# A change to a kernel

A Trainium2 kernel in raw Bass. Each change is traced through the code before it is run; then its result is given, and at the end why.

## The inputs

From the reference program:

~~~python
kernel_name = 'mk_prb_d1_jaxref_r4_42e5b3'
~~~

The reference program's inputs, by name, type and shape:

~~~text
L0_attn_x: float32 [8, 512, 256]
L0_attn_in_proj_w: float32 [512, 256]
L0_attn_in_proj_b: float32 [512]
L0_attn_conv_w: float32 [256, 1, 4]
L0_attn_conv_b: float32 [256]
L0_attn_bc_w: float32 [32, 256]
L0_attn_bc_b: float32 [32]
L0_attn_dt_w: float32 [256, 256]
L0_attn_dt_b: float32 [256]
L0_attn_A_log: float32 [256, 16]
L0_attn_D: float32 [256]
L0_attn_out_w: float32 [256, 256]
L0_attn_out_b: float32 [256]
L0_attn_ln_g: float32 [256]
L0_attn_ln_b: float32 [256]
L0_ffn_rw1: float32 [256, 256]
L0_ffn_rb1: float32 [256]
L0_ffn_rw2: float32 [256, 8]
L0_ffn_rb2: float32 [8]
L0_ffn_we1: float32 [8, 256, 1024]
L0_ffn_be1: float32 [8, 1024]
L0_ffn_we2: float32 [8, 1024, 256]
L0_ffn_be2: float32 [8, 256]
~~~

## The kernel

This version passes the check below. Parts that the changes do not touch are left out, as marked.

~~~python
from contextlib import ExitStack
import concourse.bass as bass
from concourse import mybir
from concourse.alu_op_type import AluOpType as ALU
ACT = mybir.ActivationFunctionType
AX = mybir.AxisListType
F32 = mybir.dt.float32
BF16 = mybir.dt.bfloat16
I32 = mybir.dt.int32
P = 128
B, L, D = 8, 512, 256
KD = D // P
NST, TAPS = 16, 4
E, H, TOPK = 8, 1024, 2
KH = H // P
TOK = B * L
TT = TOK // P
TB = L // P
EPS = 1e-5
MT = TOPK * TOK // P + E - 1
STEPS = 9
assert STEPS * B - 1 == MT
MC = MT + 3
# ... lines 24 to 26 left out
W_IN, W_BC, W_DT, W_OUT, NW = 0, 512, 608, 864, 1120
K_ID, K_IOTA, K_J, K_128, K_RST, K_TOK, K_PAD, NK = 0, 128, 256, 256 + MC, 288 + MC, 544 + MC, 576 + MC, 577 + MC
def held(eng, value):
    return value if isinstance(value, int) else eng.to_reg(value)
def build(nc, x, cols, rows, wmix, wroute, brows, we1, we2, consts, constb, out):
    ctx = ExitStack()
    with ctx:
        def sb(name, shape, dt=F32):
            return ctx.enter_context(nc.sbuf_tensor(name, shape, dt))
        def sem(name):
            return ctx.enter_context(nc.semaphore(name))
        psum = {n: ctx.enter_context(nc.psum_tensor("ps_" + n, [P, 512], F32))
                for n in ("up0", "up1", "tr0", "tr1", "yx", "bb", "bc", "fr")}
        xn_d = nc.dram_tensor("xn_scratch", [TOK, D], F32, kind="Internal").ap()
        xnt_d = nc.dram_tensor("xnt_scratch", [B * P, KD * L], F32, kind="Internal").ap()
        w1 = sb("w1", [P, E, KD, H])
        w2 = sb("w2", [P, E, KH, D])
# ... lines 44 to 53 left out
        te_i = sb("te_i", [P, MC], I32)
        gid = sb("gid", [P, MC], I32)
        sid = sb("sid", [P, MC], I32)
        wslot = sb("wslot", [P, MC])
        gcur = sb("gcur", [P, 1], I32)
        scur = sb("scur", [P, 1], I32)
        stat = sb("stat", [P, TB, 6])
        mv = sb("mv", [P, TB, 2])
        rstd = sb("rstd", [P, TB])
        ring = sb("ring", [P, 2, KD, L])
# ... lines 64 to 71 stand in the diff
        y = sb("y", [P, KD, L])
        xtok = sb("xtok", [P, TB, D])
        xg = sb("xg", [P, D])
        xgt = sb("xgt", [P, KD, P])
        th = sb("th", [P, H])
        ht = sb("ht", [P, KH, P])
        yo = sb("yo", [P, D])
        rt_i = sb("rt_i", [P, TB], I32)
        scrap = sb("scrap", [P, 1])
        rt_t = sb("rt_t", [P, TB])
        RSQ = 12
        def rsqrt(dve, res, var, ti, tf, done, c):
            dve.tensor_scalar(var, var, EPS, None, ALU.add).then_inc(done, 1)
            dve.wait_ge(done, c + 1)
            dve.tensor_single_scalar(ti, var.bitcast(I32), 1, ALU.logical_shift_right).then_inc(done, 1)
            dve.wait_ge(done, c + 2)
            dve.tensor_scalar(res.bitcast(I32), ti, -1.0, float(0x5F3759DF), ALU.mult, ALU.add).then_inc(done, 1)
            for step in range(3):
                dve.wait_ge(done, c + 3 + 3 * step)
                dve.tensor_tensor(tf, res, res, ALU.mult).then_inc(done, 1)
                dve.wait_ge(done, c + 4 + 3 * step)
                dve.scalar_tensor_tensor(tf, tf, -0.5, var, ALU.mult, ALU.mult).then_inc(done, 1)
                dve.wait_ge(done, c + 5 + 3 * step)
                dve.scalar_tensor_tensor(res, tf, 1.5, res, ALU.add, ALU.mult).then_inc(done, 1)
            dve.wait_ge(done, c + RSQ)
        s_const = sem("s_const")
        s_w = sem("s_w")
        def flat(a):
# ... lines 100 to 114 stand in the diff
        rv = [gs, dtt]
        rt = y
        wr = th[:, 0:KD * 264].rearrange("p (k n) -> p k n", k=KD)
        logit = xtok[:, 0, :].rearrange("p (t e) -> p t e", e=E)
        x_v = x.rearrange("(b j p) d -> b p j d", p=P, j=TB)
        xn_v = xn_d.rearrange("(b j p) d -> b p j d", p=P, j=TB)
        out_v = out.rearrange("(b j p) d -> b p j d", p=P, j=TB)
        we1_v = we1.rearrange("e (k p) h -> e p k h", p=P)
        xnt_v = xnt_d.rearrange("(b p) (k l) -> b p k l", p=P, k=KD)
        s_l2 = sem("s_l2")
        nslot_big = xtok[:, :, :].rearrange("p j f -> p (j f)")[:, 0:E * MC]
# ... lines 126 to 135 left out
        s_k2 = sem("s_k2")
# ... lines 137 to 147 left out
        s_const2 = sem("s_const2")
        s_scaled = sem("s_scaled")
        with nc.Block() as block:
            @block.sync
            def _(sync):
                for piece in range(XP):
                    n = TT // XP
                    sync.dma_start(xall[:, piece * n:(piece + 1) * n, :],
                                   x.rearrange("(t p) d -> p t d", p=P)[:, piece * n:(piece + 1) * n, :]
                                   ).then_inc(s_x[piece], 16)
                def store(h, q):
                    sync.wait_ge(s_xn, h * 8 + 4 * q + 4)
                    sync.dma_start(xn_v[h * 2 + q], xnb[q]).then_inc(s_xnw[q], 16)
                    sync.wait_ge(s_xt, h * 4 + 2 * q + 2)
                    sync.dma_start(xnt_v[h * 2 + q], xtb[q]).then_inc(s_xtw[q], 16)
                    sync.dma_start(w1[:, bass.ds(h * 2 + q, 1), :, :], we1_v[h * 2 + q]).then_inc(s_w, 16)
                with sync.Fori(0, B // 2) as i:
                    for q in range(2):
                        store(i, q)
                for q in range(2):
                    sync.wait_ge(s_xnw[q], 16 * B // 2)
                    sync.wait_ge(s_xtw[q], 16 * B // 2)
            @block.gpsimd
            def _(pool):
                for r in range(3):
                    pool.dma_start(spare[32 * r:32 * r + 32, :], brows).then_inc(s_brow, 16)
                pool.wait_ge(s_brow, 48)
                n = [0]
                def link(ins):
                    n[0] += 1
                    ins.then_inc(s_pb, 1)
                    pool.wait_ge(s_pb, n[0])
                for part, (st_, lo, hi) in enumerate(((stage0, 0, H), (stage1, H, BW))):
                    bp = bpart[:, lo:hi]
                    link(pool.tensor_copy(bp, st_))
                    link(pool.tensor_tensor(st_, st_, bp, ALU.subtract))
                    link(pool.tensor_copy(bp[32:64, :], st_[32:64, :]))
                    link(pool.tensor_copy(bp[64:96, :], st_[64:96, :]))
                    pool.tensor_tensor(bp[64:96, :], st_[64:96, :], bp[64:96, :], ALU.subtract).then_inc(s_brd, 1)
                    pool.wait_ge(s_brd, part + 1)
                with pool.Fori(0, B // 2) as i:
                    for q in range(2):
                        n = i * 2 + q
                        xa = xall[:, bass.ts(n, TB), :]
                        normed, summed = held(pool, n * 4 + 4), held(pool, n * 2 + 1)
                        pool.wait_ge(s_const2, 48)
                        pool.wait_ge(s_xn, normed)
                        pool.tensor_tensor(xa, xa, xnb[q], ALU.add).then_inc(s_res, 1)
                        pool.wait_ge(s_const2, 48)
                        pool.wait_ge(s_res, summed)
                        pool.tensor_tensor(xa, xa, rowb[:, 0:D].unsqueeze(1).to_broadcast([P, TB, D]),
                                           ALU.add).then_inc(s_res, 1)
                        pool.wait_ge(s_res, n * 2 + 2)
                        pool.dma_start(out_v[n], xa).then_inc(s_acc, 16)
                pool.wait_ge(s_acc, 16 * B)
# ... lines 203 to 246 left out
            def _(pe):
                def turn(h, q):
                    pe.wait_ge(s_xn, h * 8 + 4 * q + 4)
                    pe.wait_ge(s_xt, h * 4 + 2 * q)
                    for k in range(KD):
                        ps = psum[f"up{k}"]
                        for j in range(TB):
                            mm = pe.transpose(ps[:, j * P:(j + 1) * P], xnb[q][:, j, k * P:(k + 1) * P], ident[:, :])
                        mm.then_inc(s_tr, 1)
                def route(h, q):
                    pe.wait_ge(s_xt, h * 4 + 2 * q + 2)
                    pe.wait_ge(s_rv, h * 4 + 2 * q)
                    for m in range(KD):
                        for k in range(KD):
                            mm = pe.matmul(psum[f"tr{m}"][:, :], wr[:, k, m * P:(m + 1) * P], xtb[q][:, k, :],
                                           start=(k == 0), stop=(k == KD - 1))
                        mm.then_inc(s_rm, 1)
                def logits(h, q):
                    pe.wait_ge(s_rs2, h * 4 + 2 * q + 2)
                    pe.wait_ge(s_lg, h * 2 + q)
                    for j in range(TB):
                        for k in range(KD):
                            mm = pe.matmul(psum["yx"][:, j * E:(j + 1) * E], rv[q][:, k, j * P:(j + 1) * P],
                                           wr[:, k, 256:264], start=(k == 0), stop=(k == KD - 1))
                    mm.then_inc(s_lg2, 1)
                pe.wait_ge(s_const, 64)
                turn(0, 0)
                turn(0, 1)
                route(0, 0)
                pe.wait_ge(s_scaled, 3)
                with pe.Fori(0, B // 2 - 1) as i:
                    turn(i + 1, 0)
                    route(i, 1)
                    logits(i, 0)
                    turn(i + 1, 1)
                    route(i + 1, 0)
                    logits(i, 1)
                route(B // 2 - 1, 1)
                logits(B // 2 - 1, 0)
                logits(B // 2 - 1, 1)
            @block.scalar
            def _(act):
                act.dma_start(col[:, :], cols).then_inc(s_const, 16)
                act.dma_start(ident[:, :], consts[:, K_ID:K_ID + P]).then_inc(s_const, 16)
                act.dma_start(wr, wroute).then_inc(s_const, 16)
                act.dma_start(wm[:, :, :], wmix).then_inc(s_const, 16)
                act.dma_start(gam[:, :], rows[0:D].partition_broadcast(P)).then_inc(s_const2, 16)
# ... lines 294 to 300 stand in the diff
                        act.wait_ge(s_tr, h * 4 + 2 * q + k + 1)
                        act.activation(xtb[q][:, k, :], psum[f"up{k}"][:, :], ACT.Copy).then_inc(s_xt, 1)
                def hidden(h, q):
                    act.wait_ge(s_rs2, h * 4 + 2 * q)
                    for m in range(KD):
                        act.wait_ge(s_rm, h * 4 + 2 * q + m + 1)
                        act.activation(rv[q][:, m, :], psum[f"tr{m}"][:, :], ACT.Identity,
# ... lines 308 to 319 left out
                with act.Fori(0, B // 2 - 1) as i:
# ... lines 321 to 323 left out
                    copy_xt(i + 1, 1)
                    hidden(i + 1, 0)
                    copy_logits(i, 1)
# ... lines 327 to 333 stand in the diff
        k_iota, k_j = ks[:, K_IOTA - P:K_J - P], ks[:, K_J - P:K_128 - P]
        k_128, k_rst = ks[:, K_128 - P:K_RST - P], ks[:, K_RST - P:K_TOK - P]
        k_tok, k_pad = ks[:, K_TOK - P:K_PAD - P], ks[:, K_PAD - P:NK - P]
        both = th[:, P:2 * P].bitcast(BF16)
        KT = TOPK * TT
        pv = th[:, 256:1024].rearrange("p (n c) -> p n c", c=KT)
        slotf, af, bf, idv, wv, l01, e2 = (pv[:, i, :] for i in range(7))
        sloti, ai, bi = (pv[:, i, :].bitcast(I32) for i in range(7, 10))
        em = pv[:, 10, :]
        cnt, nt, sinc, st = em[:, 0:8], em[:, 8:16], em[:, 16:24], em[:, 24:32]
        st128, unit = em[:, 32:40], em[:, 40:48]
# ... lines 345 to 354 stand in the diff
        s_both = sem("s_both")
        s_cum = sem("s_cum")
        s_val = sem("s_val")
        s_ob = sem("s_ob")
        s_obh = sem("s_obh")
        s_oa = sem("s_oa")
# ... lines 361 to 507 stand in the diff
        s_an0 = sem("s_an0")
        s_xnt = sem("s_xnt")
        s_xtok = sem("s_xtok")
# ... lines 511 to 553 left out
        bcf = sp[0:PARTS, 1, :]
        yx_y, tr_x = psum["yx"][:, 0:D], psum["tr1"][:, 0:D]
        F_G0, F_G1, F_IN0, F_IN1, F_BC, F_DT0, F_DT1, F_OUT = range(5, 13)
        FS = 8
        F_OUT_LAST = F_OUT - 5
        def positive(n):
            return not isinstance(n, int) or n > 0
# ... lines 561 to 574 stand in the diff
                    load_xtok(b + 1)
                load_xtok(B - 1)
            @block.gpsimd
            def _(pool):
                def gather(j):
                    if positive(j):
                        pool.wait_ge(s_xg, j * 16)
                    pool.tensor_copy(gcur[:, :], gid[:, bass.ds(j, 1)]).then_inc(s_gc, 1)
                    this, last = held(pool, j + 1), held(pool, j)
                    pool.wait_ge(s_tab, 2)
                    pool.wait_ge(s_gc, this)
                    if positive(j):
                        pool.wait_ge(s_xtr, last)
                    pool.indirect_dma_start(xg[:, :], None, xn_d[:, :],
                                            bass.IndirectOffsetOnAxis(ap=gcur[:, :], axis=0)).then_inc(s_xg, 16)
                def scatter(s, b, i):
# ... lines 591 to 594 left out
                    pool.tensor_copy(scur[:, :], sid[:, bass.ds(s, 1)]).then_inc(s_sc, 1)
                    this = held(pool, s + 1)
                    pool.wait_ge(s_tab, 2)
                    pool.wait_ge(s_sc, this)
                    pool.wait_ge(s_y, this)
                    pool.indirect_dma_start(out[:, :], bass.IndirectOffsetOnAxis(ap=scur[:, :], axis=0), yo[:, :], None,
                                            bounds_check=TOK - 1, oob_is_err=False,
                                            compute_op=ALU.add).then_inc(s_sct, 16)
                def add_state(b, i, r):
# ... lines 604 to 609 left out
                    pool.tensor_tensor(y[:, :, :], y[:, :, :], ring[:, r, :, :], ALU.add).then_inc(s_sum, 1)
                def finish(b, tiles):
                    pool.wait_ge(s_zn, (b + 1) * TB)
                    pool.tensor_tensor(xtok[:, :, :], xtok[:, :, :],
                                       gam[:, :].unsqueeze(1).to_broadcast([P, TB, D]), ALU.mult).then_inc(s_zg, 1)
                    pool.wait_ge(s_sct, tiles * 16)
                    pool.wait_ge(s_zg, b + 1)
                    pool.dma_start(out_v[b], xtok[:, :, :], accum_op=ALU.add).then_inc(s_acc, 16)
                def step(b, i, prev=None, last=False):
# ... lines 619 to 621 left out
                    if not (last and i >= STEPS - 4):
                        gather(s + 3)
                    if not (last and i == STEPS - 1):
                        scatter(s, b, i)
                    if i < IN:
# ... lines 627 to 632 stand in the diff
                for i in range(4):
                    step(0, i)
                with pool.Fori(0, B - 1) as b:
                    for i in range(4, STEPS):
# ... lines 637 to 639 left out
                for i in range(4, STEPS):
                    step(B - 1, i, last=True)
# ... lines 642 to 646 left out
            def _(act):
                act.activation(aneg, aneg, ACT.Exp).then_inc(s_an, 1)
# ... lines 649 to 654 left out
                def gate_in(b, m, f):
# ... lines 656 to 658 left out
                    act.activation(gs[:, m, :], psum["fr"][:, :], ACT.Identity,
# ... lines 660 to 662 left out
                    act.activation(sp[:, m, :], gs[:, m, :], ACT.Tanh, scale=0.5).then_inc(s_gt, 1)
                def conv_tanh(b):
                    for m in range(KD):
                        act.wait_ge(s_tap, b * 8 + 8)
                        act.activation(xsv[:, m, :], xc[:, m, :], ACT.Tanh, scale=0.5).then_inc(s_ct, 1)
# ... lines 668 to 673 stand in the diff
                def dt_in(b, m, f):
                    act.wait_ge(s_frdy, f + 1)
                    if m == 1:
                        act.wait_ge(s_part, b * 5 + 5)
                    act.activation(sp[:, m, :], psum["fr"][:, :], ACT.Abs,
                                   bias=col[:, C_DTB + m:C_DTB + m + 1]).then_inc(s_sp, 1)
                    act.activation(xsv[:, m, :], psum["fr"][:, :], ACT.Identity,
                                   bias=col[:, C_DTB + m:C_DTB + m + 1]).then_inc(s_ffree, 1)
                def exp_dt(b):
                    act.wait_ge(s_sp, b * 4 + 2)
                    act.activation(sp[:, :, :], sp[:, :, :], ACT.Exp, scale=-1.0).then_inc(s_sp, 1)
                def ln_dt(b):
                    act.wait_ge(s_sp, b * 4 + 3)
                    act.activation(sp[:, :, :], sp[:, :, :], ACT.Ln, bias=1.0).then_inc(s_sp, 1)
                    act.activation(scrap[:, :], col[:, 0:1], ACT.Exp)
                def decay(b, i, r):
# ... lines 690 to 692 left out
                    act.wait_ge(s_dafree, g + 1)
# ... lines 694 to 697 left out
                def copy_x(j):
                    act.wait_ge(s_xtr, j + 1)
                    if positive(j):
                        act.wait_ge(s_up, j * 2)
                    act.activation(xgt[:, :, :], tr_x.rearrange("p (k c) -> p k c", k=KD), ACT.Copy).then_inc(s_xtc, 1)
                def tanh_h(j, h):
                    act.wait_ge(s_up, j * 2 + h + 1)
                    if h == 0 and positive(j):
                        act.wait_ge(s_t, j * 2)
                    act.activation(th[:, h * 512:(h + 1) * 512], psum[f"up{h}"][:, :], ACT.Tanh,
                                   scale=0.5).then_inc(s_th, 1)
# ... lines 709 to 716 left out
                def weigh(j):
# ... lines 718 to 720 left out
                    act.activation(yo[:, :], yx_y, ACT.Copy, scale=wslot[:, bass.ds(j, 1)]).then_inc(s_y, 1)
                def step(b, i, last=False):
# ... lines 723 to 741 left out
                    if not (last and i >= STEPS - 3):
                        copy_x(s + 2)
                    if not (last and i == STEPS - 1):
# ... lines 745 to 749 left out
                    if i == 6 and prepare:
                        dt_in(b + 1, 0, f + F_DT0)
                    if i == 7 and prepare:
# ... lines 753 to 768 stand in the diff
                with act.Fori(0, B - 1) as b:
                    for i in range(2, STEPS):
                        step(b, i)
                    for i in range(2):
                        step(b + 1, i)
                for i in range(2, STEPS):
                    step(B - 1, i, last=True)
# ... lines 776 to 783 stand in the diff
                def conv(b, m, f):
                    dve.wait_ge(s_ffree, f + 1)
                    w = C_CW + TAPS * m
                    at = b * 8 + 4 * m
                    dve.tensor_scalar(xc[:, m, :], xs[:, m, 0:L], col[:, w:w + 1], col[:, C_CB + m:C_CB + m + 1],
                                      ALU.mult, ALU.add).then_inc(s_tap, 1)
                    for t in range(1, TAPS):
                        dve.wait_ge(s_tap, at + t)
                        dve.scalar_tensor_tensor(xc[:, m, :], xs[:, m, t:t + L], col[:, w + t:w + t + 1], xc[:, m, :],
                                                 ALU.mult, ALU.add).then_inc(s_tap, 1)
                def gate(b, m):
                    dve.wait_ge(s_gt, b * KD + m + 1)
                    dve.scalar_tensor_tensor(gs[:, m, :], sp[:, m, :], 1.0, gs[:, m, :], ALU.add,
                                             ALU.mult).then_inc(s_gs, 1)
                def conv_act(b):
                    for m in range(KD):
                        dve.wait_ge(s_ct, b * KD + m + 1)
                        dve.scalar_tensor_tensor(xc[:, m, :], xsv[:, m, :], 1.0, xc[:, m, :], ALU.add,
                                                 ALU.mult).then_inc(s_xv, 1)
                def bc_parts(b, f):
                    dve.wait_ge(s_ffree, f + 1)
                    if positive(b):
                        dve.wait_ge(s_bcp, b)
                    dve.tensor_copy(bcnext[:, :], bcf).then_inc(s_part, 1)
                    dve.wait_ge(s_part, b * 5 + 1)
                    dve.tensor_tensor(bcf, bcf, bcnext[:, :], ALU.subtract).then_inc(s_part, 1)
                    dve.wait_ge(s_part, b * 5 + 2)
                    for r in (1, 2):
                        dve.tensor_copy(bcnext[32 * r:32 * r + 32, :], bcf[32 * r:32 * r + 32, :]).then_inc(s_part, 1)
                    dve.wait_ge(s_part, b * 5 + 4)
                    dve.tensor_tensor(bcnext[64:96, :], bcf[64:96, :], bcnext[64:96, :], ALU.subtract).then_inc(s_part, 1)
                def take_bc(b):
                    if positive(b):
                        dve.wait_ge(s_bcr, b * NST)
                    dve.wait_ge(s_part, b * 5 + 5)
                    dve.tensor_copy(bcpart[:, :], bcnext[:, :]).then_inc(s_bcp, 1)
                def inputs(b):
                    if positive(b):
                        dve.wait_ge(s_da, b * NST * KD)
                    dve.wait_ge(s_sp, b * 4 + 4)
                    dve.scalar_tensor_tensor(dtt[:, :, :], xsv, 0.0, sp[:, :, :], ALU.max, ALU.add).then_inc(s_dtt, 1)
                    dve.wait_ge(s_dtt, b + 1)
                    dve.scalar_tensor_tensor(u[:, :, :], xc, 0.5, dtt[:, :, :], ALU.mult, ALU.mult).then_inc(s_u, 1)
# ... lines 827 to 855 left out
                    dve.tensor_tensor(row, row, psum["bc"][:, :].unsqueeze(1).to_broadcast([P, KD, L]),
                                      ALU.mult).then_inc(s_hc, 1)
# ... lines 858 to 887 left out
                def step(b, i, prev=None, last=False):
# ... lines 889 to 911 left out
                    if i == 6 and prepare:
                        bc_parts(b + 1, f + F_BC)
                    if i == 8 and prepare:
                        take_bc(b + 1)
                        inputs(b + 1)
                        gated(b)
                        hidden(s + 1, 0)
# ... lines 919 to 932 stand in the diff
                with dve.Fori(0, B - 1) as b:
                    for i in range(3, STEPS):
# ... lines 935 to 937 left out
                for i in range(3, STEPS - 1):
                    step(B - 1, i, last=True)
# ... lines 940 to 945 left out
            def _(pe):
                def project(at, rows_out, f, src):
                    if positive(f):
                        pe.wait_ge(s_ffree, f)
                    for k in range(KD):
                        mm = pe.matmul(psum["fr"][0:rows_out, :], wm[:, k, at:at + rows_out], src[:, k, :],
                                       start=(k == 0), stop=(k == KD - 1))
                    mm.then_inc(s_frdy, 1)
                def proj_in(b, m, f):
                    if m == 0:
                        pe.wait_ge(s_xnt, b * 16 + 16)
                    project(W_IN + m * P, P, f, xnt)
                def proj_bc(b, f):
                    pe.wait_ge(s_xv, b * KD + KD)
                    project(W_BC, PARTS, f, xc)
                def proj_dt(m, f):
                    project(W_DT + m * P, P, f, xc)
                def proj_out(b, f):
                    pe.wait_ge(s_yg, b + 1)
                    pe.wait_ge(s_ffree, f)
                    for o, (bank, ready) in enumerate((("fr", s_frdy), ("bc", s_o1))):
                        for c in range(2):
# ... lines 968 to 971 left out
                            for k in range(KD):
                                mm = pe.matmul(dst, y[:, k, j * P:(j + 1) * P], wm[:, k, W_OUT:W_OUT + D],
# ... lines 974 to 991 left out
                def turn_x(j):
# ... lines 993 to 995 left out
                    for k in range(KD):
                        mm = pe.transpose(tr_x[:, k * P:(k + 1) * P], xg[:, k * P:(k + 1) * P], ident[:, :])
                    mm.then_inc(s_xtr, 1)
                def expert(j):
                    return pe.value_load(te_i[0:1, bass.ds(j, 1)], min_val=0, max_val=E - 1)
                def up(j, e, h):
# ... lines 1002 to 1008 left out
                    for k in range(KD):
                        mm = pe.matmul(psum[f"up{h}"][:, :], xgt[:, k, :], w1[:, bass.ds(e, 1), k, cs],
                                       start=False, stop=(k == KD - 1))
                    mm.then_inc(s_up, 1)
                def turn_h(j, followed=True):
                    for h in range(2):
# ... lines 1015 to 1019 left out
                        for c in range(4):
                            at = (4 * h + c) * P
                            mm = pe.transpose(psum[f"tr{h}"][:, c * P:(c + 1) * P], th[:, at:at + P], ident[:, :])
                        mm.then_inc(s_t, 1)
                def down(j, e, half):
# ... lines 1025 to 1030 left out
                    for k in range(half * KH // 2, (half + 1) * KH // 2):
                        mm = pe.matmul(yx_y, ht[:, k, :], w2[:, bass.ds(e, 1), k, :], start=False, stop=(k == KH - 1))
                    if half == 1:
                        mm.then_inc(s_dn, 1)
                def step(b, i, last=False):
# ... lines 1036 to 1067 left out
                    if i == 6 and prepare:
                        proj_dt(0, f + F_DT0)
                    if i < IN:
                        spread_c(b, i, 1)
                    if i == 8:
                        proj_out(b, f + (F_OUT_LAST if last else F_OUT))
                    if first_layer:
# ... lines 1075 to 1091 stand in the diff
                    for i in range(2, STEPS):
                        step(b, i)
                    for i in range(2):
                        step(b + 1, i)
                for i in range(2, STEPS):
                    step(B - 1, i, last=True)
    return nc
_ORDER = ("x", "cols", "rows", "wmix", "wroute", "brows", "we1", "we2", "consts", "constb")
def kernel(**inputs):
# ... lines 1101 to 1129 left out
    one = np.ones((P, 1), np.float32)
    reset = (np.arange(E * TT) % TT != 0).astype(np.float32)
    lay["consts"] = np.concatenate([
        np.eye(P, dtype=np.float32), one * p, one * np.arange(MC, dtype=np.float32),
# ... lines 1134 to 1147 left out
~~~

## The check

Each version is built for the chip and then run in the instruction-level simulator with its race detector on. The run must end, and the outputs must be finite and agree with the reference within bounds. A version can fail by a data race, a semaphore race, a deadlock, NaN or inf, wrong values, a read of memory that it has not written, or a refusal by the build. The simulator fills memory that was never written with NaN and refuses most reads of bytes that still belong to an earlier tile.

## Change 1, to the kernel above

~~~diff
--- before.py
+++ after.py
@@ -64,8 +64,8 @@
         da = sb("da", [P, 2, KD, L])
         xx = sb("xx", [P, 2, KD, L])
         xnt, xc = xx[:, 0, :, :], xx[:, 1, :, :]
-        gs = sb("gs", [P, KD, L])
-        dtt = sb("dtt", [P, KD, L])
+        gd = sb("gd", [P, 2, KD, L])
+        gs, dtt = gd[:, 0, :, :], gd[:, 1, :, :]
         u = sb("u", [P, KD, L])
         xs = sb("xs", [P, KD, L + TAPS - 1])
         sp = sb("sp", [P, KD, L])
@@ -100,15 +100,15 @@
             return a.rearrange("p k l -> p (k l)")
         xall = w2.rearrange("p e k d -> p (e k) d")[:, 0:TT, :]
         xnb = [da[:, q, :, :].rearrange("p k (j f) -> p (k j) f", j=2) for q in range(2)]
-        head = flat(u[:, :, :])
+        head = flat(sp[:, :, :])
         stat1 = head[:, 0:6 * TT].rearrange("p (t s) -> p t s", s=6)
         mv1 = head[:, 6 * TT:8 * TT].rearrange("p (t s) -> p t s", s=2)
         rstd1, tf1 = head[:, 8 * TT:9 * TT], head[:, 9 * TT:10 * TT]
         ti1 = head[:, 10 * TT:11 * TT].bitcast(I32)
-        rowb = flat(u[:, :, :])[:, 384:384 + D + E]
-        ks = flat(sp[:, :, :])[:, 0:NK - P]
-        tri = flat(sp[:, :, :])[:, NK - P:NK - P + P // 2].bitcast(BF16)
-        ones = flat(sp[:, :, :])[:, NK - P // 2:NK].bitcast(BF16)
+        rowb = flat(sp[:, :, :])[:, 384:384 + D + E]
+        ks = flat(u[:, :, :])[:, 0:NK - P]
+        tri = flat(u[:, :, :])[:, NK - P:NK - P + P // 2].bitcast(BF16)
+        ones = flat(u[:, :, :])[:, NK - P // 2:NK].bitcast(BF16)
         spare = w2.rearrange("p e k d -> p (e k d)")[0:PARTS, TT * D:TT * D + BW]
         stage0, stage1 = spare[:, 0:H], spare[:, H:BW]
         xtb = [xnt, xc]
@@ -294,7 +294,7 @@
                 act.dma_start(rowb, rows[D:2 * D + E].partition_broadcast(P)).then_inc(s_const2, 16)
                 act.dma_start(sel[:, :], constb[0:PARTS, 2 * P:2 * P + 32]).then_inc(s_const2, 16)
                 act.dma_start(ks, consts[:, P:NK]).then_inc(s_k2, 16)
-                act.dma_start(flat(sp[:, :, :])[:, NK - P:NK].bitcast(BF16), constb[:, 0:2 * P]).then_inc(s_k2, 16)
+                act.dma_start(flat(u[:, :, :])[:, NK - P:NK].bitcast(BF16), constb[:, 0:2 * P]).then_inc(s_k2, 16)
                 def copy_xt(h, q):
                     act.wait_ge(s_xtw[q], h * 16)
                     for k in range(KD):
@@ -327,7 +327,7 @@
                 hidden(B // 2 - 1, 1)
                 copy_logits(B // 2 - 1, 0)
                 copy_logits(B // 2 - 1, 1)
-        smalls = [flat(dtt[:, :, :])[:, i * 256:(i + 1) * 256] for i in range(4)] + \
+        smalls = [flat(y[:, :, :])[:, i * 256:(i + 1) * 256] for i in range(4)] + \
                  [xtok[:, i, :] for i in range(1, 4)] + [flat(ht[:, :, :])[:, i * 256:(i + 1) * 256] for i in range(4)]
         et = [a.rearrange("p (e t) -> p e t", e=E) for a in smalls]
         lg, rank, beats, top0, top1, incl, slot, tmp, nslot = et[:9]
@@ -345,10 +345,9 @@
         CH = 8
         NCH = KT // CH
         ob = [ring[:, q, :, :].rearrange("p k (a c) -> p (k a) c", c=P) for q in range(2)]
-        oa = [flat(y[:, :, :])[:, 0:CH * MC].rearrange("p (a c) -> p a c", c=MC),
-              flat(u[:, :, :])[:, 0:CH * MC].rearrange("p (a c) -> p a c", c=MC)]
-        ov = [a.rearrange("p b k l -> p (b k l)")[:, 0:CH * 2 * MC].rearrange("p (a v c) -> p a v c", v=2, c=MC)
-              for a in (da[:, :, :, :], xx[:, :, :, :])]
+        pair = [a.rearrange("p b k l -> p (b k l)") for a in (da[:, :, :, :], gd[:, :, :, :])]
+        oa = [a[:, 2 * CH * MC:3 * CH * MC].rearrange("p (a c) -> p a c", c=MC) for a in pair]
+        ov = [a[:, 0:2 * CH * MC].rearrange("p (a v c) -> p a v c", v=2, c=MC) for a in pair]
         s_dch = sem("s_dch")
         s_l = sem("s_l")
         s_e2 = sem("s_e2")
@@ -361,147 +360,6 @@
         s_ov = sem("s_ov")
         s_idm = sem("s_idm")
         s_tab = sem("s_tab")
-        with nc.Block() as block:
-            @block.sync
-            def _(sync):
-                for e in range(E):
-                    sync.dma_start(w2[:, e, :, :], we2[e].rearrange("(k p) d -> p k d", p=P)).then_inc(s_w, 16)
-            @block.scalar
-            def _(act):
-                act.wait_ge(s_l, 1)
-                act.activation(e2[:, 0:TT], l01[:, 0:TT], ACT.Exp).then_inc(s_e2, 1)
-            @block.gpsimd
-            def _(pool):
-                def weights_in(i, q, first=False):
-                    placed, rows_in = held(pool, i * 2 + q - 1), held(pool, i * 2 + q + 1)
-                    pool.wait_ge(s_val, 1)
-                    if not first:
-                        pool.wait_ge(s_idm, placed)
-                    pool.wait_ge(s_oa, rows_in)
-                    pool.tensor_tensor(ov[q][:, :, 1, :], oa[q],
-                                       wv[:, bass.ts(i * 2 + q, CH)].unsqueeze(2).to_broadcast([P, CH, MC]),
-                                       ALU.mult).then_inc(s_ov, 1)
-                weights_in(0, 0, True)
-                weights_in(0, 1, True)
-                with pool.Fori(1, NCH // 2) as i:
-                    weights_in(i, 0)
-                    weights_in(i, 1)
-            @block.tensor
-            def _(pe):
-                pe.wait_ge(s_both, 1)
-                pe.matmul(psum["bb"][:, 0:256], tri, both, start=True, stop=True).then_inc(s_cum, 1)
-                pe.matmul(psum["bc"][:, 0:256], ones, both, start=True, stop=True).then_inc(s_cum, 1)
-                def place(i, q, a, first, last):
-                    return pe.matmul(psum["fr"][:, 0:2 * MC], ob[q][:, a, :],
-                                     ov[q][:, a, :, :].rearrange("p v c -> p (v c)"), start=first, stop=last)
-                def chunk(i, q, first, last):
-                    pe.wait_ge(s_ob, i * 2 + q + 1)
-                    pe.wait_ge(s_ov, i * 2 + q + 1)
-                    for a in range(CH):
-                        mm = place(i, q, a, first and a == 0, last and a == CH - 1)
-                    mm.then_inc(s_idm, 1)
-                chunk(0, 0, True, False)
-                chunk(0, 1, False, False)
-                with pe.Fori(1, NCH // 2 - 1) as i:
-                    chunk(i, 0, False, False)
-                    chunk(i, 1, False, False)
-                chunk(NCH // 2 - 1, 0, False, False)
-                chunk(NCH // 2 - 1, 1, False, True)
-            @block.vector
-            def _(dve):
-                steps = [0]
-                def link(ins):
-                    steps[0] += 1
-                    ins.then_inc(s_dch, 1)
-                    dve.wait_ge(s_dch, steps[0])
-                dve.wait_ge(s_k2, 32)
-                dve.wait_ge(s_const2, 48)
-                link(dve.tensor_tensor(lg, logit.rearrange("p t e -> p e t"),
-                                       rowb[:, D:D + E].unsqueeze(2).to_broadcast([P, E, TT]), ALU.add))
-                link(dve.memset(rank, 0.0))
-                for j in range(E):
-                    one = lg[:, j:j + 1, :]
-                    if j > 0:
-                        dve.tensor_tensor(beats[:, 0:j, :], one.to_broadcast([P, j, TT]), lg[:, 0:j, :], ALU.is_gt).then_inc(s_l2, 1)
-                    if j < E - 1:
-                        dve.tensor_tensor(beats[:, j + 1:E, :], one.to_broadcast([P, E - 1 - j, TT]),
-                                          lg[:, j + 1:E, :], ALU.is_ge).then_inc(s_l2, 1)
-                    if 0 < j < E - 1:
-                        dve.wait_ge(s_l2, 2 * j + 1)
-                        link(dve.memset(beats[:, j, :], 0.0))
-                        link(dve.tensor_tensor(rank, rank, beats, ALU.add))
-                    elif j == 0:
-                        dve.wait_ge(s_l2, 1)
-                        link(dve.tensor_tensor(rank[:, 1:E, :], rank[:, 1:E, :], beats[:, 1:E, :], ALU.add))
-                    else:
-                        dve.wait_ge(s_l2, 2 * j)
-                        link(dve.tensor_tensor(rank[:, 0:j, :], rank[:, 0:j, :], beats[:, 0:j, :], ALU.add))
-                dve.tensor_scalar(both.rearrange("p (e t) -> p e t", e=E), rank, float(TOPK), None,
-                                  ALU.is_lt).then_inc(s_both, 1)
-                for k, top in enumerate((top0, top1)):
-                    link(dve.tensor_scalar(top, rank, float(k), None, ALU.is_equal))
-                    link(dve.tensor_tensor(tmp, top, lg, ALU.mult))
-                    link(dve.tensor_reduce(af[:, k * TT:(k + 1) * TT], tmp.rearrange("p e t -> p t e"), AX.X, ALU.add))
-                dve.tensor_tensor(l01[:, 0:TT], af[:, TT:2 * TT], af[:, 0:TT], ALU.subtract).then_inc(s_l, 1)
-                dve.wait_ge(s_cum, 2)
-                tot = psum["bc"][:, 0:256]
-                link(dve.tensor_tensor_scan(incl.rearrange("p e t -> p (e t)"), k_rst, tot, 0.0, ALU.mult, ALU.add))
-                link(dve.tensor_tensor(slot, incl, tot.rearrange("p (e t) -> p e t", e=E), ALU.subtract))
-                link(dve.tensor_copy(cnt, incl[:, :, TT - 1]))
-                link(dve.tensor_tensor(tmp, cnt.unsqueeze(2).to_broadcast([P, E, TT]),
-                                       k_128.unsqueeze(1).to_broadcast([P, E, TT]), ALU.is_gt))
-                link(dve.tensor_reduce(nt, tmp, AX.X, ALU.add))
-                link(dve.memset(unit, 1.0))
-                link(dve.tensor_tensor_scan(sinc, unit, nt, 0.0, ALU.mult, ALU.add))
-                link(dve.tensor_tensor(st, sinc, nt, ALU.subtract))
-                link(dve.tensor_scalar(st128, st, float(P), None, ALU.mult))
-                link(dve.tensor_tensor(slot, slot, psum["bb"][:, 0:256].rearrange("p (e t) -> p e t", e=E), ALU.add))
-                link(dve.tensor_tensor(slot, slot, st128.unsqueeze(2).to_broadcast([P, E, TT]), ALU.add))
-                for k, top in enumerate((top0, top1)):
-                    link(dve.tensor_tensor(tmp, top, slot, ALU.mult))
-                    link(dve.tensor_reduce(slotf[:, k * TT:(k + 1) * TT], tmp.rearrange("p e t -> p t e"), AX.X, ALU.add))
-                link(dve.tensor_copy(sloti, slotf))
-                link(dve.tensor_single_scalar(ai, sloti, 7, ALU.logical_shift_right))
-                link(dve.tensor_single_scalar(bi, sloti, P - 1, ALU.bitwise_and))
-                link(dve.tensor_copy(af, ai))
-                link(dve.tensor_copy(bf, bi))
-                link(dve.tensor_tensor(idv.rearrange("p (k t) -> p k t", k=TOPK),
-                                       k_tok.unsqueeze(1).to_broadcast([P, TOPK, TT]),
-                                       bf.rearrange("p (k t) -> p k t", k=TOPK), ALU.subtract))
-                dve.wait_ge(s_e2, 1)
-                link(dve.tensor_scalar(l01[:, TT:2 * TT], e2[:, 0:TT], 1.0, None, ALU.add))
-                link(dve.reciprocal(wv[:, 0:TT], l01[:, TT:2 * TT]))
-                dve.tensor_tensor(wv[:, TT:2 * TT], e2[:, 0:TT], wv[:, 0:TT], ALU.mult).then_inc(s_val, 1)
-                def one_hot(i, q, first=False):
-                    if not first:
-                        dve.wait_ge(s_ov, i * 2 + q - 1)
-                    dve.tensor_tensor(oa[q], k_j.unsqueeze(1).to_broadcast([P, CH, MC]),
-                                      af[:, bass.ts(i * 2 + q, CH)].unsqueeze(2).to_broadcast([P, CH, MC]),
-                                      ALU.is_equal).then_inc(s_oa, 1)
-                    if not first:
-                        dve.wait_ge(s_idm, i * 2 + q - 1)
-                    dve.tensor_tensor(ob[q], k_iota.unsqueeze(1).to_broadcast([P, CH, P]),
-                                      bf[:, bass.ts(i * 2 + q, CH)].unsqueeze(2).to_broadcast([P, CH, P]),
-                                      ALU.is_equal).then_inc(s_obh, 1)
-                    dve.wait_ge(s_oa, i * 2 + q + 1)
-                    dve.tensor_tensor(ov[q][:, :, 0, :], oa[q],
-                                      idv[:, bass.ts(i * 2 + q, CH)].unsqueeze(2).to_broadcast([P, CH, MC]),
-                                      ALU.mult).then_inc(s_ob, 1)
-                one_hot(0, 0, True)
-                one_hot(0, 1, True)
-                with dve.Fori(1, NCH // 2) as i:
-                    one_hot(i, 0)
-                    one_hot(i, 1)
-                big = nslot_big.rearrange("p (c e) -> p c e", e=E)
-                link(dve.tensor_tensor(big, st.unsqueeze(1).to_broadcast([P, MC, E]),
-                                       k_j.unsqueeze(2).to_broadcast([P, MC, E]), ALU.is_le))
-                link(dve.tensor_reduce(wslot[:, :], big, AX.X, ALU.add))
-                link(dve.tensor_scalar(te_i[:, :], wslot[:, :], -1.0, None, ALU.add))
-                dve.wait_ge(s_idm, NCH)
-                ids = psum["fr"][:, 0:MC]
-                link(dve.tensor_scalar(sid[:, :], ids, k_pad, None, ALU.add))
-                dve.tensor_copy(wslot[:, :], psum["fr"][:, MC:2 * MC]).then_inc(s_tab, 1)
-                dve.tensor_scalar(gid[:, :], ids, k_pad, float(TOK - 1), ALU.add, ALU.min).then_inc(s_tab, 1)
         s_sum = sem("s_sum")
         s_dafree = sem("s_dafree")
         s_an = sem("s_an")
@@ -561,14 +419,17 @@
         with nc.Block() as block:
             @block.sync
             def _(sync):
-                sync.dma_start(xnt, xnt_v[0]).then_inc(s_xnt, 16)
-                sync.dma_start(xtok[:, :, :], xn_v[0]).then_inc(s_xtok, 16)
                 def load_xnt(b):
                     sync.wait_ge(s_frdy, b * FS - FS + F_G1 + 1)
                     sync.dma_start(xnt, xnt_v[b]).then_inc(s_xnt, 16)
                 def load_xtok(b):
                     sync.wait_ge(s_acc, (b + B) * 16)
                     sync.dma_start(xtok[:, :, :], xn_v[b]).then_inc(s_xtok, 16)
+                sync.dma_start(xnt, xnt_v[0]).then_inc(s_xnt, 16)
+                for e in range(E):
+                    sync.dma_start(w2[:, e, :, :], we2[e].rearrange("(k p) d -> p k d", p=P)).then_inc(s_w, 16)
+                sync.wait_ge(s_tab, 2)
+                sync.dma_start(xtok[:, :, :], xn_v[0]).then_inc(s_xtok, 16)
                 load_xnt(1)
                 with sync.Fori(0, B - 2) as b:
                     load_xnt(b + 2)
@@ -627,6 +488,20 @@
                         add_state(b, i, 1)
                     if i == 3 and prev is not None:
                         finish(prev, s + 1)
+                def weights_in(i, q, first=False):
+                    placed, rows_in = held(pool, i * 2 + q - 1), held(pool, i * 2 + q + 1)
+                    pool.wait_ge(s_val, 1)
+                    if not first:
+                        pool.wait_ge(s_idm, placed)
+                    pool.wait_ge(s_oa, rows_in)
+                    pool.tensor_tensor(ov[q][:, :, 1, :], oa[q],
+                                       wv[:, bass.ts(i * 2 + q, CH)].unsqueeze(2).to_broadcast([P, CH, MC]),
+                                       ALU.mult).then_inc(s_ov, 1)
+                weights_in(0, 0, True)
+                weights_in(0, 1, True)
+                with pool.Fori(1, NCH // 2) as i:
+                    weights_in(i, 0)
+                    weights_in(i, 1)
                 pool.wait_ge(s_acc, 16 * B)
                 for j in range(3):
                     gather(j)
@@ -668,6 +543,8 @@
                 def bc_in(b, f):
                     if positive(b):
                         act.wait_ge(s_gs, b * KD)
+                    else:
+                        act.wait_ge(s_dch, 1)
                     act.wait_ge(s_frdy, f + 1)
                     act.activation(bcf, psum["fr"][0:PARTS, :], ACT.Identity,
                                    bias=col[0:PARTS, C_BCB:C_BCB + 1]).then_inc(s_ffree, 1)
@@ -753,16 +630,18 @@
                         exp_dt(b + 1)
                 conv_in(0, 0, 0)
                 conv_in(0, 1, 1)
-                copy_x(0)
+                act.wait_ge(s_l, 1)
+                act.activation(e2[:, 0:TT], l01[:, 0:TT], ACT.Exp).then_inc(s_e2, 1)
                 conv_tanh(0)
-                for h in range(2):
-                    tanh_h(0, h)
-                copy_x(1)
                 bc_in(0, 2)
                 dt_in(0, 0, 3)
                 dt_in(0, 1, 4)
                 exp_dt(0)
                 ln_dt(0)
+                copy_x(0)
+                for h in range(2):
+                    tanh_h(0, h)
+                copy_x(1)
                 act.wait_ge(s_an, 2)
                 for i in range(2):
                     step(0, i)
@@ -776,8 +655,6 @@
             @block.vector
             def _(dve):
                 dve.memset(xs[:, :, 0:TAPS - 1], 0.0).then_inc(s_an0, 1)
-                for r in range(2):
-                    dve.memset(da[:, r, :, 0], 0.0).then_inc(s_dafree, 1)
                 dve.wait_ge(s_an, 1)
                 dve.tensor_scalar(aneg, aneg, -1.0, None, ALU.mult).then_inc(s_an, 1)
                 dve.wait_ge(s_an0, 1)
@@ -919,14 +796,109 @@
                         hidden(s + 1, 1)
                         add_xn(b, f + F_OUT)
                         start_sum(b + 1)
+                steps = [0]
+                def link(ins):
+                    steps[0] += 1
+                    ins.then_inc(s_dch, 1)
+                    dve.wait_ge(s_dch, steps[0])
+                dve.wait_ge(s_k2, 32)
+                dve.wait_ge(s_const2, 48)
+                link(dve.tensor_tensor(lg, logit.rearrange("p t e -> p e t"),
+                                       rowb[:, D:D + E].unsqueeze(2).to_broadcast([P, E, TT]), ALU.add))
+                link(dve.memset(rank, 0.0))
+                for j in range(E):
+                    one = lg[:, j:j + 1, :]
+                    if j > 0:
+                        dve.tensor_tensor(beats[:, 0:j, :], one.to_broadcast([P, j, TT]), lg[:, 0:j, :], ALU.is_gt).then_inc(s_l2, 1)
+                    if j < E - 1:
+                        dve.tensor_tensor(beats[:, j + 1:E, :], one.to_broadcast([P, E - 1 - j, TT]),
+                                          lg[:, j + 1:E, :], ALU.is_ge).then_inc(s_l2, 1)
+                    if 0 < j < E - 1:
+                        dve.wait_ge(s_l2, 2 * j + 1)
+                        link(dve.memset(beats[:, j, :], 0.0))
+                        link(dve.tensor_tensor(rank, rank, beats, ALU.add))
+                    elif j == 0:
+                        dve.wait_ge(s_l2, 1)
+                        link(dve.tensor_tensor(rank[:, 1:E, :], rank[:, 1:E, :], beats[:, 1:E, :], ALU.add))
+                    else:
+                        dve.wait_ge(s_l2, 2 * j)
+                        link(dve.tensor_tensor(rank[:, 0:j, :], rank[:, 0:j, :], beats[:, 0:j, :], ALU.add))
+                dve.tensor_scalar(both.rearrange("p (e t) -> p e t", e=E), rank, float(TOPK), None,
+                                  ALU.is_lt).then_inc(s_both, 1)
+                for k, top in enumerate((top0, top1)):
+                    link(dve.tensor_scalar(top, rank, float(k), None, ALU.is_equal))
+                    link(dve.tensor_tensor(tmp, top, lg, ALU.mult))
+                    link(dve.tensor_reduce(af[:, k * TT:(k + 1) * TT], tmp.rearrange("p e t -> p t e"), AX.X, ALU.add))
+                dve.tensor_tensor(l01[:, 0:TT], af[:, TT:2 * TT], af[:, 0:TT], ALU.subtract).then_inc(s_l, 1)
                 conv(0, 0, 0)
                 conv(0, 1, 1)
+                dve.wait_ge(s_cum, 2)
+                tot = psum["bc"][:, 0:256]
+                link(dve.tensor_tensor_scan(incl.rearrange("p e t -> p (e t)"), k_rst, tot, 0.0, ALU.mult, ALU.add))
+                link(dve.tensor_tensor(slot, incl, tot.rearrange("p (e t) -> p e t", e=E), ALU.subtract))
+                link(dve.tensor_copy(cnt, incl[:, :, TT - 1]))
+                link(dve.tensor_tensor(tmp, cnt.unsqueeze(2).to_broadcast([P, E, TT]),
+                                       k_128.unsqueeze(1).to_broadcast([P, E, TT]), ALU.is_gt))
+                link(dve.tensor_reduce(nt, tmp, AX.X, ALU.add))
+                link(dve.memset(unit, 1.0))
+                link(dve.tensor_tensor_scan(sinc, unit, nt, 0.0, ALU.mult, ALU.add))
+                link(dve.tensor_tensor(st, sinc, nt, ALU.subtract))
+                link(dve.tensor_scalar(st128, st, float(P), None, ALU.mult))
+                link(dve.tensor_tensor(slot, slot, psum["bb"][:, 0:256].rearrange("p (e t) -> p e t", e=E), ALU.add))
+                link(dve.tensor_tensor(slot, slot, st128.unsqueeze(2).to_broadcast([P, E, TT]), ALU.add))
+                for k, top in enumerate((top0, top1)):
+                    link(dve.tensor_tensor(tmp, top, slot, ALU.mult))
+                    link(dve.tensor_reduce(slotf[:, k * TT:(k + 1) * TT], tmp.rearrange("p e t -> p t e"), AX.X, ALU.add))
+                link(dve.tensor_copy(sloti, slotf))
+                link(dve.tensor_single_scalar(ai, sloti, 7, ALU.logical_shift_right))
+                link(dve.tensor_single_scalar(bi, sloti, P - 1, ALU.bitwise_and))
+                link(dve.tensor_copy(af, ai))
+                link(dve.tensor_copy(bf, bi))
+                link(dve.tensor_tensor(idv.rearrange("p (k t) -> p k t", k=TOPK),
+                                       k_tok.unsqueeze(1).to_broadcast([P, TOPK, TT]),
+                                       bf.rearrange("p (k t) -> p k t", k=TOPK), ALU.subtract))
+                dve.wait_ge(s_e2, 1)
+                link(dve.tensor_scalar(l01[:, TT:2 * TT], e2[:, 0:TT], 1.0, None, ALU.add))
+                link(dve.reciprocal(wv[:, 0:TT], l01[:, TT:2 * TT]))
+                dve.tensor_tensor(wv[:, TT:2 * TT], e2[:, 0:TT], wv[:, 0:TT], ALU.mult).then_inc(s_val, 1)
+                def one_hot(i, q, first=False):
+                    if not first:
+                        dve.wait_ge(s_ov, i * 2 + q - 1)
+                    dve.tensor_tensor(oa[q], k_j.unsqueeze(1).to_broadcast([P, CH, MC]),
+                                      af[:, bass.ts(i * 2 + q, CH)].unsqueeze(2).to_broadcast([P, CH, MC]),
+                                      ALU.is_equal).then_inc(s_oa, 1)
+                    if not first:
+                        dve.wait_ge(s_idm, i * 2 + q - 1)
+                    dve.tensor_tensor(ob[q], k_iota.unsqueeze(1).to_broadcast([P, CH, P]),
+                                      bf[:, bass.ts(i * 2 + q, CH)].unsqueeze(2).to_broadcast([P, CH, P]),
+                                      ALU.is_equal).then_inc(s_obh, 1)
+                    dve.wait_ge(s_oa, i * 2 + q + 1)
+                    dve.tensor_tensor(ov[q][:, :, 0, :], oa[q],
+                                      idv[:, bass.ts(i * 2 + q, CH)].unsqueeze(2).to_broadcast([P, CH, MC]),
+                                      ALU.mult).then_inc(s_ob, 1)
                 conv_act(0)
+                one_hot(0, 0, True)
+                one_hot(0, 1, True)
+                bc_parts(0, 2)
+                take_bc(0)
+                with dve.Fori(1, NCH // 2) as i:
+                    one_hot(i, 0)
+                    one_hot(i, 1)
+                big = nslot_big.rearrange("p (c e) -> p c e", e=E)
+                link(dve.tensor_tensor(big, st.unsqueeze(1).to_broadcast([P, MC, E]),
+                                       k_j.unsqueeze(2).to_broadcast([P, MC, E]), ALU.is_le))
+                link(dve.tensor_reduce(wslot[:, :], big, AX.X, ALU.add))
+                link(dve.tensor_scalar(te_i[:, :], wslot[:, :], -1.0, None, ALU.add))
+                dve.wait_ge(s_idm, NCH)
+                ids = psum["up0"][:, 0:MC]
+                link(dve.tensor_scalar(sid[:, :], ids, k_pad, None, ALU.add))
+                dve.tensor_copy(wslot[:, :], psum["up0"][:, MC:2 * MC]).then_inc(s_tab, 1)
+                dve.tensor_scalar(gid[:, :], ids, k_pad, float(TOK - 1), ALU.add, ALU.min).then_inc(s_tab, 1)
+                for r in range(2):
+                    dve.memset(da[:, r, :, 0], 0.0).then_inc(s_dafree, 1)
+                inputs(0)
                 for h in range(2):
                     hidden(0, h)
-                bc_parts(0, 2)
-                take_bc(0)
-                inputs(0)
                 start_sum(0)
                 for i in range(3):
                     step(0, i)
@@ -1075,17 +1047,37 @@
                         turn_h(s + 1, followed=not (last and i >= STEPS - 3))
                 proj_in(0, 0, 0)
                 proj_in(0, 1, 1)
+                pe.wait_ge(s_both, 1)
+                pe.matmul(psum["bb"][:, 0:256], tri, both, start=True, stop=True).then_inc(s_cum, 1)
+                pe.matmul(psum["bc"][:, 0:256], ones, both, start=True, stop=True).then_inc(s_cum, 1)
+                def place(i, q, a, first, last):
+                    return pe.matmul(psum["up0"][:, 0:2 * MC], ob[q][:, a, :],
+                                     ov[q][:, a, :, :].rearrange("p v c -> p (v c)"), start=first, stop=last)
+                def chunk(i, q, first, last):
+                    pe.wait_ge(s_ob, i * 2 + q + 1)
+                    pe.wait_ge(s_ov, i * 2 + q + 1)
+                    for a in range(CH):
+                        mm = place(i, q, a, first and a == 0, last and a == CH - 1)
+                    mm.then_inc(s_idm, 1)
+                proj_bc(0, 2)
+                proj_dt(0, 3)
+                proj_dt(1, 4)
+                chunk(0, 0, True, False)
+                chunk(0, 1, False, False)
+                with pe.Fori(1, NCH // 2 - 1) as i:
+                    chunk(i, 0, False, False)
+                    chunk(i, 1, False, False)
+                chunk(NCH // 2 - 1, 0, False, False)
+                chunk(NCH // 2 - 1, 1, False, True)
                 turn_x(0)
+                pe.wait_ge(s_tab, 2)
+                e = expert(0)
                 pe.wait_ge(s_brd, 2)
                 pe.wait_ge(s_w, 16 * 2 * E)
-                e = expert(0)
                 for h in range(2):
                     up(0, e, h)
                 turn_x(1)
                 turn_h(0)
-                proj_bc(0, 2)
-                proj_dt(0, 3)
-                proj_dt(1, 4)
                 for i in range(2):
                     step(0, i)
                 with pe.Fori(0, B - 1) as b:
~~~

### Trace

1. Hunks in order.
 - `gs`, `dtt` become halves of one tensor `gd`.
 - `head` and `rowb` move from `u` to `sp`; `ks`, `tri`, `ones` move from `sp` to `u`.
 - The constb DMA follows them into `u`.
 - `smalls` 0 to 3 move from `dtt` to `y`.
 - `oa` and `ov` become slices of `da` and `gd`.
 - The separate routing block is deleted; its sync, act, pool, pe and dve parts are spread into the main block.
 - Sync loads `w2` in the main block and holds the first `xtok` load for `s_tab` 2.
 - Pool runs `weights_in` before `gather`.
 - `bc_in` gains a wait on `s_dch` for b = 0.
 - Act gains the `e2` Exp, and its copy_x/tanh_h calls go later.
 - The `da` column-0 memsets go later on DVE.
 - DVE interleaves routing with conv, `conv_act` and B/C parts.
 - PE places into bank `up0` instead of `fr` and waits `s_tab` 2 before `expert(0)`.

2. Sizes. MT = 2*32 + 7 = 71, MC = 74, CH = 8, so CH*MC = 592. `ov` takes elements 0 to 1183 and `oa` 1184 to 1775 of a 2048-element pair, so they are disjoint and inside. `gd` holds exactly what `gs` and `dtt` held. KT = 64 and NCH = 8.

3. Does `sp` get overwritten while `rowb` is needed? `rowb[:, D:D+E]` is `sp` elements 640 to 647. `bcf` is `sp[0:PARTS, 1, :]`, elements 512 to 1023. The only main-block reader of `rowb` printed is the `lg` add, the first `link`, which makes `s_dch` 1. `act.wait_ge(s_dch, 1)` stands before the `bcf` write, and `dt_in` follows it on Act. This closes.

4. Does `u` lose `ks` or `tri` early? `inputs(0)` is the printed writer of `u`. It comes after the last `k_pad` read on DVE, and the `sid` read is linked. The `gid` read of `k_pad` has no wait before `inputs(0)`, but the `u` write there comes after `dve.wait_ge(s_sp, b * 4 + 4)`, two memsets and `dve.wait_ge(s_dtt, b + 1)`; `s_dtt` is raised by a DVE instruction later in that queue. The VectorE queue is strict FIFO by the Trainium skill's PSUM page, so that later instruction's increment, once waited for, covers the earlier `gid` read.

5. Does `gd` collide? `ov[1]` covers all of `gs` and part of `dtt`. `dtt` is next written by `inputs(0)`, after `dve.wait_ge(s_idm, NCH)`, meaning all eight chunks have finished. `gs` is written by `gate_in`, whose fr indices are 5 and 6. PE produces those projections after the first five, and none is printed before `step(0, i)`, so its matmuls follow the chunks in program order. The call lines are left out.

6. `da` memsets: they follow `s_idm` 8, and PE's last `place` reads are then done. `s_dafree` is still raised twice, before Act's `decay` can pass.

7. Is there a cycle? DVE passes `s_both`, then `s_l`. Act's two `conv_in` calls need only fr 0 and 1; `conv` follows `s_l`, and Act's Exp needs `s_l` 1. DVE needs `s_cum` 2, which PE gives after `s_both`, and `s_e2` 1, which precedes `conv_tanh`. `conv_act(0)` gives `s_xv` 2, `proj_bc` gives `s_frdy` 3, and `bc_in` gives `s_ffree` 3. `bc_parts` reaches `s_part` 5, `dt_in(0, 1, 4)` passes, and PE enters `chunk(0, 0)`. DVE's `one_hot(1, 0)` needs `s_ov` 1 and `s_idm` 1, both reachable. No cycle shows.

8. Bank `up0`: `place` starts once and accumulates to chunk 8. DVE reads `up0` for `sid`, `wslot`, `gid`. PE's `up(0, e, 0)` comes after `pe.wait_ge(s_tab, 2)`, and both unlinked reads raise `s_tab`. The bank is ordered, and `te_i` likewise, because its write is linked before `s_tab`.

9. `xtok`: top1, incl, slot and `big` live there. The load waits `s_tab` 2, after all their readers. `th` and `ht` are rewritten only downstream of `up`, which follows `s_tab`.

10. Each reader of the routing tables now needs its own order, since the block end is gone. Readers: PE `te_i` (closed above), Act `wslot` in `weigh` (downstream of PE's wait), Pool `gid` in `gather`, Pool `sid` in `scatter`. `gather(0)` in order: `positive(0)` is false, so there is no first wait. Then comes `pool.tensor_copy(gcur[:, :], gid[:, bass.ds(j, 1)]).then_inc(s_gc, 1)`. Only after it stands `pool.wait_ge(s_tab, 2)`. The wait guards the indirect DMA, not the copy. Does anything earlier on Pool stand in?

11. Pool's queue before that copy: `weights_in(0, 0)`, `weights_in(0, 1)`, loop trips i = 1, 2, 3, then `pool.wait_ge(s_acc, 16 * B)`. For i = 3, q = 1 the waits are `s_val` 1, `s_idm` 6 and `s_oa` 8. `s_acc` 128 was already reached in the first block, where Pool waits for the same value. None of these implies `s_tab`.

12. What does DVE need to write `gid`? It waits `s_idm` 8. Chunk 8 on PE waits `s_ov` 8, which is the increment of that last `weights_in(3, 1)`. So Pool issues the `gid` read directly behind the multiply that PE still needs before placing the last eight columns. The write comes a chunk of eight matmuls, an `s_idm` wait and two further DVE operations later. `s_gc`, raised by the copy, is waited on by Pool alone, so nothing orders the read against the DVE write of `gid`. Before the change the block boundary lay between them.

13. Consequences: `gcur` takes `gid` column 0 before it is written, int32 fill. The gather itself then waits for `s_tab` 2, so its bad index would be used only later. The DVE write of `gid`, unordered with the Pool read, occurs before `s_tab` reaches 2. `gather(1)` is safe through `s_xg` 16, and the first scatter's `sid` read comes after gather(0) passed `s_tab`.

14. Remaining places: `w2` loads follow the block that used `xall` and the spare rows, and PE waits `s_w` 16*2*E = 256 from w1 and w2 together. `s_tab` has two increments, `s_cum` two, `s_idm` eight.

15. Weighing: the one fault found is the unguarded `gid` copy in `gather(0)`, present on every schedule. It is a Pool read and a DVE write of the same bytes with no semaphore between. It is also a read of unwritten memory, but the integer copy yields no NaN by itself and the index use is delayed. The forecast is that the race detector names it first, with the unwritten read as the alternative.

Verdict before the run: it fails with a data race (chance of passing: 5 in 100).

### Result

The version read memory that it had not written, or went out of bounds.

~~~text
RuntimeError: Attempt to read data for sbuf tensor gid (id: 18) accessed memory that's uninitialized
~~~

## Trying a fix

Steps 10 to 13 found it: the uninitialized read of `gid` is the `gcur` copy in `gather(0)`, ahead of `s_tab` 2. The copy itself needs that wait. Inside `gather` it protects every call; `scatter`'s `sid` copy follows in Pool order.

~~~diff
--- before.py
+++ after.py
@@ -441,4 +441,5 @@
                     if positive(j):
                         pool.wait_ge(s_xg, j * 16)
+                    pool.wait_ge(s_tab, 2)
                     pool.tensor_copy(gcur[:, :], gid[:, bass.ds(j, 1)]).then_inc(s_gc, 1)
                     this, last = held(pool, j + 1), held(pool, j)
~~~

`s_tab` reaches 2 only when the `gid` write completes, so the copy reads finished indices. The wait adds no cycle: DVE's path to `s_tab` needs Pool's eight `weights_in` calls, which stand earlier in the queue, and PE places all chunks before `turn_x(0)`. No count changes. The remaining risk is a second overlap among the moved tables that the first error hid, perhaps in left-out lines; the printed readers look ordered. Chance of passing: 84 in 100.

The patched version passed the check.

The run confirms that the read of `gid` was the fault and that it hid no second failure in this check; the patched version was not run on a chip. The patch cures it: the second `s_tab` increment is the `gid` write itself. It gives up no valid overlap, because the copy needs that write. The later `pool.wait_ge(s_tab, 2)` in `gather` is now redundant, and moving it up would have served.

## Why change 1 failed

The check decides the case: it fails a version for a `tensor_copy` that reads SBUF memory that it has not written, whatever is done with the value afterwards.

The same lines stood in the passing kernel, where the end of the separate routing block protected them.

On a chip (not run) the copy would pick up stale bytes, and the indirect DMA would then use them as row indices for the first tile. By the code this harms the result; it is not a checker quirk.

The trace in hindsight. Steps 10 to 12 found the fault, and their counts hold. The wrong step is 15, which ranked the race first and rests on the delayed use noted in 13: "the integer copy yields no NaN by itself and the index use is delayed". That treated an unwritten read as mattering only through NaN or through the later use of the index. The check counts the read itself, so the copy is refused when it executes, and in the simulator `gcur` never takes the fill that step 13 gives it.

Step 12 had already put the read well ahead of the write, so step 15 should have ranked the unwritten read first.

Step 4 also leans on FIFO order, behind the wait on `s_dtt`. The Trainium skill's VectorE page warns that the DRAIN does not make a same-engine read-after-write safe with no semaphore between; the case here has the wait on `s_dtt` between. The trace named no separate second fault, and the run of the patched version showed none.

To carry over. When a block boundary is removed, check that each consumer's first read of the table is ordered after the producer's write, by a wait of its own or by an earlier one, and not just the DMA that uses the copied value. If that read is reached before the first write of those bytes, expect an unwritten read rather than only a race.
